# A change to a kernel

A Trainium2 kernel in Tile for eight cores. Each change is traced through the code before it is run; then its result is given, and at the end why.

## The inputs

From the reference program:

~~~python
kernel_name = 'mk_decoder_postln_d1_seqx_r4_1c490b'
~~~

The reference program's inputs, by name, type and shape, before any split over the cores:

~~~text
x: bfloat16 [16, 256, 512]
fside_S2_0: bfloat16 [256]
ctx_2048: bfloat16 [16, 256, 512]
L0_attn_w_norm: bfloat16 [512]
L0_attn_W_in: bfloat16 [2576, 512]
L0_attn_w_conv: bfloat16 [1024, 1, 4]
L0_attn_dt_bias: bfloat16 [16]
L0_attn_A_log: bfloat16 [16]
L0_attn_W_h2i: bfloat16 [1024, 16]
L0_attn_W_out: bfloat16 [512, 1024]
L0_xattn_k: bfloat16 [32, 512]
L0_ffn_W: bfloat16 [512, 512]
L0_ffn_b: bfloat16 [512]
L0_ffn_lora_A: bfloat16 [8, 16, 512]
L0_ffn_lora_B: bfloat16 [8, 512, 16]
L0_ffn_gate_w: bfloat16 [8, 512]
L0_ffn_gate_b: bfloat16 [8]
~~~

## The kernel

This version passes the check below.

~~~python
import numpy as np
import ml_dtypes
import concourse.tile as tile
import concourse.bass as bass
from concourse import mybir
BF = mybir.dt.bfloat16
F32 = mybir.dt.float32
U16 = mybir.dt.uint16
ALU = mybir.AluOpType
ACT = mybir.ActivationFunctionType
N_CORES = 8
def input_shard_spec():
    ax = ("core_a", "core_b", "hbm")
    return {"x": (ax, None, None), "ctx_2048": (ax, None, None)}
def _const_table():
    I = np.eye(128)
    J = I[::-1]
    bo = np.kron(np.eye(8), np.kron(np.ones((8, 8)), np.eye(2)))
    sel16 = np.zeros((128, 256))
    for h in range(16):
        sel16[h, h * 16:(h + 1) * 16] = 1.0
    selx = np.zeros((128, 8, 16))
    for c in range(8):
        selx[:64, c, 2 * c] = 1.0 / 64
        selx[64:, c, 2 * c + 1] = 1.0 / 64
    selT = np.zeros((128, 2, 16))
    for p in range(128):
        for t in range(2):
            selT[p, t, t * 8 + p // 16] = 1.0
    t = np.concatenate([I, selx.reshape(128, -1), selT.reshape(128, -1), J, bo, 2 * I, sel16, np.repeat(I, 2, axis=1)], axis=1)
    return t.astype(ml_dtypes.bfloat16)
def kernel(tc, ins, outs):
    nc = tc.nc
    out = outs[0]
    x_d, ctx_d = ins["x"], ins["ctx_2048"]
    tabn = _const_table()
    ncol = tabn.shape[1]
    tab_d = nc.inline_tensor(tabn, name="ctab")
    iota_d = nc.inline_tensor(np.tile(np.arange(8, dtype=np.float32), (128, 1)), name="iota8")
    kpad_d = nc.dram_tensor("kpad", [32, 640], BF)
    import contextlib
    es = contextlib.ExitStack()
    with es:
        wp = es.enter_context(tc.sbuf_pool(name="w", bufs=1))
        ps = es.enter_context(tc.psum_pool(name="ps", bufs=1))
        BUFS = dict(pj=3, cv=1, mm=1, acc=2, tr=1)
        TAG = dict(pbc="pj", pxi="pj", pz="pj", pdt="pj", pcv="cv", pyi="cv", pga="cv", pxt="mm", pxm="mm", pgr="mm", py="mm", pdr="mm", pgk="mm",
                   pY="pj", pr1="acc", po="acc", pf="pj")
        def psum(name, dt=F32, shape=(128, 512)):
            t = TAG.get(name, "tr")
            return ps.tile(list(shape), dt, name=name, tag=t, bufs=BUFS[t])
        krev = wp.tile([32, 640], BF, name="krev")
        nc.gpsimd.memset(krev[:], 0.0)
        grow = wp.tile([1, 136], BF, name="grow")
        nc.gpsimd.memset(grow[:], 0.0)
        warm = wp.tile([128, 512], BF, name="warm")
        nc.vector.memset(warm[:], 0.0)
        nc.scalar.preload_act_table_set("natural_log_exp_and_others")
        x_sb = wp.tile([128, 4, 512], BF, name="x_sb")
        def ldx(p):
            for b in range(2):
                nc.sync.dma_start(out=x_sb[b:128:2, 2 * p:2 * p + 2, :], in_=x_d[b, 128 * p:128 * p + 128, :].rearrange("(q t) d -> t q d", q=2))
        tab = wp.tile([128, ncol], BF, name="tab")
        wn = wp.tile([128, 512], BF, name="wn")
        WiT = wp.tile([128, 4, 2576], BF, name="WiT")
        Wi = ins["L0_attn_W_in"]
        def wi(a, n):
            nc.sync.dma_start_transpose(out=WiT[:, :, a:a + n], in_=Wi[a:a + n, :])
        ldx(0)
        ldx(1)
        nc.sync.dma_start(out=wn[:], in_=bass.AP(tensor=ins["L0_attn_w_norm"], offset=0, ap=[[0, 128], [1, 512]]))
        nc.sync.dma_start(out=tab[:, 0:288], in_=tab_d[:, 0:288])
        wi(2048, 528)
        dtb = wp.tile([16, 1], BF, name="dtb")
        nc.gpsimd.dma_start(out=dtb[:], in_=ins["L0_attn_dt_bias"][:].unsqueeze(1))
        alog = wp.tile([128, 2], BF, name="alog")
        for t in range(2):
            nc.gpsimd.dma_start(out=alog[:, t:t + 1], in_=bass.AP(tensor=ins["L0_attn_A_log"], offset=8 * t, ap=[[1, 8], [0, 16], [1, 1]]))
        wcv = wp.tile([128, 8, 4], BF, name="wcv")
        nc.gpsimd.dma_start(out=wcv[:], in_=ins["L0_attn_w_conv"].rearrange("(c p) o k -> p c (o k)", p=128))
        wi(1024, 256)
        wi(1280, 256)
        nc.sync.dma_start(out=tab[:, 288:ncol], in_=tab_d[:, 288:ncol])
        wi(1536, 256)
        wi(1792, 256)
        kraw = wp.tile([32, 512], BF, name="kraw")
        nc.sync.dma_start(out=kraw[:], in_=ins["L0_xattn_k"][:, :])
        wi(0, 512)
        wi(512, 512)
        wh = wp.tile([128, 8, 16], BF, name="wh")
        nc.sync.dma_start(out=wh[:], in_=ins["L0_attn_W_h2i"].rearrange("(c p) h -> p c h", p=128))
        ctx = wp.tile([128, 4, 512], BF, name="ctx")
        for b in range(2):
            nc.sync.dma_start(out=ctx[b:128:2], in_=ctx_d[b].rearrange("(q t) d -> t q d", q=4))
        WoT = wp.tile([128, 8, 512], BF, name="WoT")
        nc.sync.dma_start_transpose(out=WoT[:], in_=ins["L0_attn_W_out"][:, :])
        WfT = wp.tile([128, 4, 512], BF, name="WfT")
        GA = wp.tile([128, 4, 144], BF, name="GA")
        I = tab[:, 0:128]
        SELX = tab[:, 128:256].rearrange("p (c m) -> p c m", c=8)
        SELT = tab[:, 256:288].rearrange("p (c m) -> p c m", c=2)
        J = tab[:, 288:416]
        BO = tab[:, 416:544]
        I2 = tab[:, 544:672]
        SEL16 = tab[0:16, 672:928]
        IP = tab[:, 928:1184].rearrange("p (a b) -> p a b", b=2)
        nc.gpsimd.tensor_copy(out=krev[:, 0:512], in_=kraw[:, ::-1])
        nc.sync.dma_start(out=kpad_d[:, :], in_=krev[:])
        tp = es.enter_context(tc.sbuf_pool(name="tp", bufs=3))
        Tg = []
        for g in range(4):
            Tt = tp.tile([128, 8, 512], BF, name="T")
            Tg.append(Tt)
            nc.sync.dma_start(out=Tt[:],
                              in_=bass.AP(tensor=kpad_d, offset=g * 8 * 640, ap=[[1, 128], [640, 8], [1, 512]]))
            if g == 1:
                nc.sync.dma_start_transpose(out=WfT[:], in_=ins["L0_ffn_W"][:, :])
                nc.sync.dma_start_transpose(out=GA[:, :, 0:128], in_=ins["L0_ffn_lora_A"].rearrange("e r d -> (e r) d"))
                skip = wp.tile([128, 4], BF, name="skip")
                for q in range(4):
                    nc.sync.dma_start(out=skip[:, q:q + 1], in_=bass.AP(tensor=ins["fside_S2_0"], offset=64 * q, ap=[[1, 64], [0, 2], [1, 1]]))
                gw = wp.tile([8, 512], BF, name="gw")
                nc.sync.dma_start(out=gw[:], in_=ins["L0_ffn_gate_w"][:, :])
                brow = wp.tile([128, 512], BF, name="brow")
                nc.sync.dma_start(out=brow[:], in_=bass.AP(tensor=ins["L0_ffn_b"], offset=0, ap=[[0, 128], [1, 512]]))
                nc.sync.dma_start(out=grow[:, 128:136], in_=ins["L0_ffn_gate_b"][:].unsqueeze(0))
                lBn = wp.tile([128, 4, 8, 16], BF, name="lBn")
                for t in range(4):
                    nc.sync.dma_start(out=lBn[:, t], in_=ins["L0_ffn_lora_B"][:, t * 128:(t + 1) * 128, :].rearrange("e p r -> p e r"))
                iota = wp.tile([128, 8], F32, name="iota")
                nc.sync.dma_start(out=iota[:], in_=iota_d[:, :])
        ones = wp.tile([1, 128], BF, name="ones")
        nc.vector.memset(ones[:], 1.0)
        mhalf = wp.tile([128, 4], F32, name="mhalf")
        nc.gpsimd.memset(mhalf[:], -0.5)
        pwarm = psum("pwarm")
        for i in range(18):
            nc.tensor.matmul(pwarm[:], warm[:, 0:128], warm[:], start=True, stop=True)
        sp = es.enter_context(tc.sbuf_pool(name="s", bufs=2))
        xnT = wp.tile([128, 4, 2, 2, 128], BF, name="xnT")
        epsr = wp.tile([128, 1], F32, name="epsr")
        nc.vector.memset(epsr[:], 1.1920929e-07)
        def after(a, b):
            tc.add_manual_dep(a.ins, b.ins.name, mybir.DependencyInfo(mybir.DependencyClass.NoSync, mybir.DependencyReason.DATA), reason="order")
        last = {}
        def rms(p):
            ss = sp.tile([128, 2], F32, name="ss")
            pt = psum("ptx", BF, (128, 4, 2, 128))
            xws = []
            for l in range(2):
                junk = sp.tile([128, 512], BF, name="junk", tag="mine0", bufs=1)
                nc.scalar.activation(out=junk[:], in_=x_sb[:, 2 * p + l], func=ACT.Square, accum_out=ss[:, l:l + 1])
                xw = sp.tile([128, 512], BF, name="xw", tag="xx", bufs=4)
                nc.vector.tensor_tensor(out=xw[:], in0=x_sb[:, 2 * p + l], in1=wn[:], op=ALU.mult)
                xws.append(xw)
            lns = sp.tile([128, 2], F32, name="lns")
            nc.scalar.activation(out=lns[:], in_=ss[:], func=ACT.Ln, scale=1.0 / 512, bias=epsr[:])
            rst = sp.tile([128, 2], F32, name="rst")
            last["rms"] = nc.scalar.activation(out=rst[:], in_=lns[:], func=ACT.Exp, scale=-0.5)
            for l in range(2):
                xn = sp.tile([128, 512], BF, name="xn", tag="xx", bufs=4)
                nc.vector.tensor_scalar(out=xn[:], in0=xws[l][:], scalar1=rst[:, l:l + 1], scalar2=None, op0=ALU.mult)
                for kt in range(4):
                    nc.tensor.transpose(pt[:, kt, l], xn[:, kt * 128:(kt + 1) * 128], I)
            nc.vector.tensor_copy(out=xnT[:, :, p], in_=pt[:])
        wcv32 = wp.tile([128, 32], F32, name="wcv32")
        with tc.high_priority():
            rms(0)
        for i in range(4):
            nc.tensor.matmul(pwarm[:], warm[:, 0:128], warm[:], start=True, stop=True)
        rms(1)
        dtb32 = wp.tile([16, 1], F32, name="dtb32")
        nA = wp.tile([128, 2], F32, name="nA")
        dt16 = wp.tile([16, 512], BF, name="dt16")
        dA = wp.tile([128, 2, 2, 128, 2], F32, name="dA")
        def dt_all():
            nc.gpsimd.tensor_copy(out=dtb32[:], in_=dtb[:])
            after(nc.scalar.activation(out=nA[:], in_=alog[:], func=ACT.Exp), last["rms"])
            nc.gpsimd.tensor_scalar(out=nA[:], in0=nA[:], scalar1=-1.0, scalar2=None, op0=ALU.mult)
            pdt = psum("pdt", F32, (128, 512))
            for kt in range(4):
                nc.tensor.matmul(pdt[0:16, :], WiT[:, kt, 2048:2064], xnT[:, kt].rearrange("p a b t -> p (a b t)"), start=(kt == 0), stop=(kt == 3))
            dab = wp.tile([16, 512], F32, name="dab")
            nc.scalar.activation(out=dab[:], in_=pdt[0:16, :], func=ACT.Abs, bias=dtb32[:])
            nc.scalar.activation(out=dab[:], in_=dab[:], func=ACT.Exp, scale=-1.0)
            nc.scalar.activation(out=dab[:], in_=dab[:], func=ACT.Ln, bias=1.0)
            drl = wp.tile([16, 512], F32, name="drl")
            nc.vector.tensor_scalar(out=drl[:], in0=pdt[0:16, :], scalar1=dtb32[:], scalar2=0.0, op0=ALU.add, op1=ALU.max)
            nc.vector.tensor_tensor(out=dt16[:], in0=drl[:], in1=dab[:], op=ALU.add)
            for t in range(2):
                pd = psum("pdr")
                nc.tensor.matmul(pd[:], SEL16[:, t * 128:(t + 1) * 128], dt16[:], start=True, stop=True)
                last["dA"] = nc.scalar.activation(out=dA[:, t].rearrange("p a t b -> p (a t b)"), in_=pd[:], func=ACT.Exp, scale=nA[:, t:t + 1])
        dg = wp.tile([128, 128, 24], BF, name="dg")
        whT = wp.tile([16, 8, 128], BF, name="whT")
        def conv_setup():
            nc.gpsimd.tensor_copy(out=wcv32[:], in_=wcv[:].rearrange("p c k -> p (c k)"))
            wcp = wcv[:, 0:6].rearrange("p c k -> p (c k)").rearrange("p (a b) -> p a b", b=2)
            for h in range(2):
                qs = slice(64 * h, 64 * h + 64)
                nc.vector.tensor_tensor(out=dg[:, qs].rearrange("p m (a b) -> p m a b", b=2), in0=IP[:, qs].unsqueeze(2).broadcast_to([128, 64, 12, 2]),
                                        in1=wcp.unsqueeze(1).broadcast_to([128, 64, 12, 2]), op=ALU.mult)
            pw = psum("pw", BF, (128, 8, 128))
            for c in range(8):
                nc.tensor.transpose(pw[0:16, c], wh[:, c], I)
            nc.scalar.copy(out=whT[:], in_=pw[0:16])
        ctxT = wp.tile([128, 2, 4, 128, 2], BF, name="ctxT")
        ctxR = wp.tile([128, 2, 4, 128, 2], BF, name="ctxR")
        skip32 = wp.tile([128, 4], F32, name="skip32")
        nc.gpsimd.tensor_copy(out=skip32[:], in_=skip[:])
        BOs = wp.tile([128, 4, 128], BF, name="BOs")
        for q in range(4):
            nc.gpsimd.tensor_scalar(out=BOs[:, q], in0=BO, scalar1=skip32[:, q:q + 1], scalar2=None, op0=ALU.mult)
        def ctx_setup(p):
            pc = psum("pc", BF, (128, 4, 2, 128))
            for l in range(2):
                for kt in range(4):
                    nc.tensor.transpose(pc[:, kt, l], ctx[:, 2 * p + l, kt * 128:(kt + 1) * 128], I)
            nc.vector.tensor_copy(out=ctxT[:, p].rearrange("p k t b -> p (k t b)"), in_=pc[:].rearrange("p k l t -> p (k l t)"))
            for hf in range(2):
                pr = psum("pr")
                nc.tensor.matmul(pr[:], J, ctxT[:, p, 2 * hf:2 * hf + 2].rearrange("p k t b -> p (k t b)"), start=True, stop=True)
                nc.scalar.copy(out=ctxR[:, p, 2 * hf:2 * hf + 2].rearrange("p k t b -> p (k t b)"), in_=pr[:])
        lB = wp.tile([128, 512], BF, name="lB")
        def ffn_setup():
            pg = psum("pg", BF, (128, 4, 8))
            for kt in range(4):
                nc.tensor.transpose(pg[:, kt], gw[:, kt * 128:(kt + 1) * 128], tab[0:8, 0:8])
            nc.vector.tensor_copy(out=GA[:, :, 128:136], in_=pg[:])
            pl = psum("pl", BF, (128, 4, 128))
            for t in range(4):
                nc.tensor.transpose(pl[:, t], lBn[:, t].rearrange("p e r -> p (e r)"), I)
            nc.vector.tensor_copy(out=lB[:], in_=pl[:].rearrange("p a b -> p (a b)"))
        xiS = wp.tile([128, 8, 518], BF, name="xiS")
        nc.gpsimd.memset(xiS[:, :, 0:6], 0.0)
        hst = [wp.tile([128, 2, 128, 2], F32, name=f"hst{p}") for p in range(2)]
        kvp = es.enter_context(tc.sbuf_pool(name="kvp", bufs=1))
        st = es.enter_context(tc.sbuf_pool(name="st", bufs=4))
        def layernorm(pb, dst, split=False):
            s6 = st.tile([128, 6], F32, name="s6")
            nc.vector.bn_stats(out=s6[:], in_=pb[:])
            mv = st.tile([128, 2], F32, name="mv")
            nc.vector.bn_aggr(out=mv[:], in_=s6[:])
            rs = st.tile([128, 1], F32, name="rs")
            nc.vector.tensor_scalar(out=rs[:], in0=mv[:, 1:2], scalar1=1e-5, scalar2=None, op0=ALU.add)
            rs2 = st.tile([128, 1], F32, name="rs2")
            nc.gpsimd.tensor_tensor(out=rs2[:], in0=rs[:], in1=mhalf[:, 0:1], op=ALU.pow)
            if split:
                nc.vector.tensor_scalar(out=dst[:, 0:256], in0=pb[:, 0:256], scalar1=mv[:, 0:1], scalar2=rs2[:], op0=ALU.subtract, op1=ALU.mult)
            nm = st.tile([128, 1], F32, name="nm")
            (nc.gpsimd if split else nc.vector).tensor_scalar(out=nm[:], in0=mv[:, 0:1], scalar1=rs2[:], scalar2=-1.0, op0=ALU.mult, op1=ALU.mult)
            h = 256 if split else 0
            nc.scalar.activation(out=dst[:, h:], in_=pb[:, h:], func=ACT.Identity, scale=rs2[:], bias=nm[:])
        def mamba(p):
            xn = xnT[:, :, p].rearrange("p k l t -> p k (l t)")
            BC = []
            for which in range(2):
                pb = psum("pbc", F32, (128, 2, 256))
                for t in range(2):
                    c0 = 2064 + which * 256 + t * 128
                    for kt in range(4):
                        nc.tensor.matmul(pb[:, t], WiT[:, kt, c0:c0 + 128], xn[:, kt], start=(kt == 0), stop=(kt == 3))
                sb = sp.tile([128, 2, 256], BF, name=f"bc{which}")
                nc.scalar.copy(out=sb[:], in_=pb[:])
                BC.append(sb)
            if p == 0:
                dt_all()
                conv_setup()
            pxm = psum("pxm")
            xsl = []
            o0 = 256 * p
            for c2 in range(4):
                pb = psum("pxi", F32, (128, 2, 256))
                for j in range(2):
                    c0 = 1024 + (c2 + 4 * j) * 128
                    for kt in range(4):
                        nc.tensor.matmul(pb[:, j], WiT[:, kt, c0:c0 + 128], xn[:, kt], start=(kt == 0), stop=(kt == 3))
                nc.scalar.copy(out=xiS[:, c2::4, 6 + o0:262 + o0], in_=pb[:])
                xs = sp.tile([128, 2, 256], BF, name="xs", bufs=4)
                xsl.append(xs)
                npe = 2 if c2 < 2 else 1
                pv = psum("pcv", F32, (128, 2, 256))
                for j in range(npe):
                    for k in range(4):
                        nc.tensor.matmul(pv[:, j], dg[:, :, (c2 + 4 * j) * 4 + k], xiS[:, c2 + 4 * j, o0 + 2 * k:o0 + 2 * k + 256], start=(k == 0), stop=(k == 3))
                silus = [nc.scalar.activation(out=xs[:, 0:npe], in_=pv[:, 0:npe], func=ACT.Silu)]
                if npe == 1:
                    c = c2 + 4
                    ca = sp.tile([128, 256], F32, name="ca")
                    nc.vector.tensor_scalar(out=ca[:], in0=xiS[:, c, o0:o0 + 256], scalar1=wcv32[:, c * 4:c * 4 + 1], scalar2=None, op0=ALU.mult)
                    for k in range(1, 4):
                        nc.vector.scalar_tensor_tensor(out=ca[:], in0=xiS[:, c, o0 + 2 * k:o0 + 2 * k + 256], scalar=wcv32[:, c * 4 + k:c * 4 + k + 1],
                                                       in1=ca[:], op0=ALU.mult, op1=ALU.add)
                    silus.append(nc.scalar.activation(out=xs[:, 1], in_=ca[:], func=ACT.Silu))
                if p == 0:
                    for a in silus:
                        after(a, last["dA"])
            for c in range(8):
                nc.tensor.matmul(pxm[0:16, 0:256], SELX[:, c], xsl[c % 4][:, c // 4], start=(c == 0), stop=(c == 7))
            g16 = sp.tile([16, 256], BF, name="g16")
            nc.vector.tensor_tensor(out=g16[:], in0=pxm[0:16, 0:256], in1=dt16[:, 256 * p:256 * p + 256], op=ALU.mult)
            pgr = psum("pgr", F32, (128, 2, 256))
            for t in range(2):
                nc.tensor.matmul(pgr[:, t], SEL16[:, t * 128:(t + 1) * 128], g16[:], start=True, stop=True)
            u = sp.tile([128, 2, 256], F32, name="u", bufs=1)
            nc.vector.tensor_tensor(out=u[:], in0=pgr[:], in1=BC[0][:], op=ALU.mult)
            for t in range(2):
                for b in range(2):
                    init = 0.0 if p == 0 else hst[0][:, t, 127, b:b + 1]
                    nc.vector.tensor_tensor_scan(out=hst[p][:, t, :, b], data0=dA[:, t, p, :, b], data1=u[:, t].rearrange("p (t b) -> p t b", b=2)[:, :, b],
                                                 initial=init, op0=ALU.mult, op1=ALU.add)
            hc = sp.tile([128, 2, 256], BF, name="hc")
            nc.vector.tensor_tensor(out=hc[:], in0=hst[p][:].rearrange("p a t b -> p a (t b)"), in1=BC[1][:], op=ALU.mult)
            py = psum("py")
            for t in range(2):
                nc.tensor.matmul(py[0:16, 0:256], SELT[:, t], hc[:, t], start=(t == 0), stop=(t == 1))
            y16 = sp.tile([16, 256], BF, name="y16")
            nc.scalar.copy(out=y16[:], in_=py[0:16, 0:256])
            zs = sp.tile([128, 8, 256], BF, name="zs")
            yz = zs
            for c2 in range(4):
                pb = psum("pz", F32, (128, 2, 256))
                for j in range(2):
                    c0 = (c2 * 2 + j) * 128
                    for kt in range(4):
                        nc.tensor.matmul(pb[:, j], WiT[:, kt, c0:c0 + 128], xn[:, kt], start=(kt == 0), stop=(kt == 3))
                a = nc.scalar.activation(out=zs[:, 2 * c2:2 * c2 + 2], in_=pb[:], func=ACT.Silu)
                if p == 0:
                    after(a, last["dA"])
            for c2 in range(4):
                pyi = psum("pyi", F32, (128, 2, 256))
                for j in range(2):
                    nc.tensor.matmul(pyi[:, j], whT[:, c2 * 2 + j], y16[:], start=True, stop=True)
                nc.vector.tensor_tensor(out=yz[:, 2 * c2:2 * c2 + 2], in0=pyi[:], in1=zs[:, 2 * c2:2 * c2 + 2], op=ALU.mult)
            vs = []
            for l in range(2):
                pr = psum("pr1")
                nc.tensor.matmul(pr[:], I2, x_sb[:, 2 * p + l], start=True, stop=False)
                for c in range(8):
                    nc.tensor.matmul(pr[:], yz[:, c, l * 128:(l + 1) * 128], WoT[:, c], start=False, stop=(c == 7))
                v = sp.tile([128, 512], BF, name=f"v{l}")
                layernorm(pr, v[:])
                vs.append(v)
            return vs
        def prep(q, v):
            p, l = q // 2, q % 2
            pt = psum("pvt", BF, (128, 4, 128))
            for kt in range(4):
                nc.tensor.transpose(pt[:, kt], v[:, kt * 128:(kt + 1) * 128], I)
            vT = sp.tile([128, 4, 64, 2], BF, name="vT")
            nc.scalar.copy(out=vT[:].rearrange("p k t b -> p (k t b)"), in_=pt[:].rearrange("p k t -> p (k t)"))
            return vT
        def mkkv(q, vT):
            p, l = q // 2, q % 2
            kv = kvp.tile([128, 4, 8, 128], BF, name="kv", bufs=2)
            for mb in range(4):
                i0 = vT[:, mb].rearrange("p (h i) b -> p h i b", i=8).unsqueeze(3).broadcast_to([128, 8, 8, 8, 2])
                i1 = ctxT[:, p, mb, 64 * l:64 * l + 64].rearrange("p (h j) b -> p h j b", j=8).unsqueeze(2).broadcast_to([128, 8, 8, 8, 2])
                nc.vector.tensor_tensor(out=kv[:, mb].rearrange("p h (i j b) -> p h i j b", i=8, j=8), in0=i0, in1=i1, op=ALU.mult)
            return kv
        def skip_term(q, v):
            w = sp.tile([128, 512], BF, name="wsk", tag="xx", bufs=4)
            nc.gpsimd.tensor_tensor(out=w[:], in0=v[:], in1=ctx[:, q], op=ALU.mult)
            pg = psum("pgk")
            nc.tensor.matmul(pg[:], BOs[:, q], w[:], start=True, stop=True)
            s = sp.tile([128, 512], BF, name="sk")
            nc.vector.tensor_tensor(out=s[:], in0=pg[:], in1=ctx[:, q], op=ALU.mult)
            nc.gpsimd.tensor_tensor(out=s[:], in0=s[:], in1=v[:], op=ALU.add)
            return s
        def conv(q, kv, hg, P):
            p, l = q // 2, q % 2
            Y = sp.tile([128, 4, 4, 128], BF, name="Y")
            for h4 in range(4):
                h = hg * 4 + h4
                py = psum("pY", F32, (128, 4, 128))
                for d in range(4):
                    nc.tensor.matmul(py[:, d:4], Tg[q][:, h, 384 - 128 * d:512 - 128 * d], kv[:, 0:4 - d, h], start=(d == 0), stop=(d == 3))
                nc.scalar.copy(out=Y[:, :, h4], in_=py[:])
            for lb in range(4):
                t0 = 64 * l + 32 * hg
                in1 = ctxR[:, p, lb, t0:t0 + 32].rearrange("p (h i) b -> p h i b", i=8).unsqueeze(3).broadcast_to([128, 4, 8, 8, 2])
                nc.vector.tensor_tensor(
                    out=P[:, lb, :, 64 * hg:64 * hg + 64].rearrange("p i (h j b) -> p h i j b", h=4, b=2),
                    in0=Y[:, lb].rearrange("p h (i j b) -> p h i j b", i=8, j=8), in1=in1, op=ALU.mult)
        def isum(q, sv, P):
            for lp in range(2):
                ls = slice(2 * lp, 2 * lp + 2)
                for n in (4, 2):
                    (nc.gpsimd if n == 4 and q < 3 else nc.vector).tensor_tensor(out=P[:, ls, 0:n], in0=P[:, ls, 0:n], in1=P[:, ls, n:2 * n], op=ALU.add)
            po = psum("po")
            for lb in range(4):
                for i in range(2):
                    nc.tensor.matmul(po[:, lb * 128:(lb + 1) * 128], P[:, lb, i], J, start=(lb == 0 and i == 0), stop=False)
            nc.tensor.matmul(po[:], I, sv[:], start=False, stop=True)
            o = sp.tile([128, 512], BF, name="x3", tag="xx", bufs=4)
            layernorm(po, o[:], split=(q == 3))
            return o
        def ffn1(q, x3):
            pt = psum("pt3", BF, (128, 4, 128))
            for kt in range(4):
                nc.tensor.transpose(pt[:, kt], x3[:, kt * 128:(kt + 1) * 128], I)
            x3T = sp.tile([128, 4, 128], BF, name="x3T")
            nc.scalar.copy(out=x3T[:], in_=pt[:])
            pga = psum("pga")
            for kt in range(4):
                nc.tensor.matmul(pga[:, 0:136], x3T[:, kt], GA[:, kt, 0:136], start=(kt == 0), stop=False)
            nc.tensor.matmul(pga[:, 0:136], ones[:], grow[:], start=False, stop=True)
            pf = psum("pf")
            x3b = sp.tile([128, 512], BF, name="x3b")
            nc.gpsimd.tensor_tensor(out=x3b[:], in0=x3[:], in1=brow[:], op=ALU.add)
            for kt in range(4):
                nc.tensor.matmul(pf[:], x3T[:, kt], WfT[:, kt], start=(kt == 0), stop=False)
            nc.tensor.matmul(pf[:], I, x3b[:], start=False, stop=False)
            return pga, pf
        def ffn2(q, pga, pf):
            lg = st.tile([128, 8], F32, name="lg")
            nc.vector.tensor_copy(out=lg[:], in_=pga[:, 128:136])
            mx = st.tile([128, 8], F32, name="mx")
            nc.vector.max(out=mx[:], in_=lg[:])
            ix = st.tile([128, 8], U16, name="ix")
            nc.vector.max_index(out=ix[:], in_max=mx[:], in_values=lg[:])
            ixf = st.tile([128, 2], F32, name="ixf")
            nc.vector.tensor_copy(out=ixf[:], in_=ix[:, 0:2])
            df = st.tile([128, 1], F32, name="df")
            nc.vector.tensor_tensor(out=df[:], in0=mx[:, 0:1], in1=mx[:, 1:2], op=ALU.subtract)
            th = st.tile([128, 1], F32, name="th")
            nc.scalar.activation(out=th[:], in_=df[:], func=ACT.Tanh, scale=0.5)
            ga = st.tile([128, 8], F32, name="ga")
            nc.vector.tensor_scalar(out=ga[:], in0=iota[:], scalar1=ixf[:, 0:1], scalar2=0.5, op0=ALU.is_equal, op1=ALU.mult)
            gb = st.tile([128, 8], F32, name="gb")
            nc.vector.tensor_scalar(out=gb[:], in0=iota[:], scalar1=ixf[:, 1:2], scalar2=0.5, op0=ALU.is_equal, op1=ALU.mult)
            gp = st.tile([128, 8], F32, name="gp")
            nc.vector.tensor_tensor(out=gp[:], in0=ga[:], in1=gb[:], op=ALU.add)
            gd = st.tile([128, 8], F32, name="gd")
            nc.vector.tensor_tensor(out=gd[:], in0=ga[:], in1=gb[:], op=ALU.subtract)
            gs = st.tile([128, 8], F32, name="gs")
            nc.vector.scalar_tensor_tensor(out=gs[:], in0=gd[:], scalar=th[:], in1=gp[:], op0=ALU.mult, op1=ALU.add)
            xa = sp.tile([128, 8, 16], BF, name="xa")
            nc.vector.tensor_tensor(out=xa[:], in0=pga[:, 0:128].rearrange("p (e r) -> p e r", e=8), in1=gs[:].unsqueeze(2).broadcast_to([128, 8, 16]), op=ALU.mult)
            pxt = psum("pxt", BF, (128, 128))
            nc.tensor.transpose(pxt[:], xa[:].rearrange("p e r -> p (e r)"), I)
            xaT = sp.tile([128, 128], BF, name="xaT")
            nc.scalar.copy(out=xaT[:], in_=pxt[:])
            nc.tensor.matmul(pf[:], xaT[:], lB[:], start=False, stop=True)
            mine = sp.tile([128, 512], BF, name="mine", tag=f"mine{q % 2}", bufs=1)
            layernorm(pf, mine[:], split=(q == 3))
            with tc.high_priority():
                inc = cc.remote_dma_broadcast_einops(outg[q], mine[:], remote_sem=cc.sems[q], repeat="R p f -> S p R f")
            cc.wait_inc(cc.sems[q], inc, acquire=[outg[q]])
            for b in range(2):
                nc.sync.dma_start(out=out.rearrange("(r b) (q t) d -> b q t r d", b=2, t=64)[b, q], in_=outg[q][b:128:2])
        def newP():
            return kvp.tile([128, 4, 8, 128], BF, name="P", bufs=2)
        v0 = mamba(0)
        ctx_setup(0)
        vT0 = prep(0, v0[0])
        vT1 = prep(1, v0[1])
        v1 = mamba(1)
        kv0 = mkkv(0, vT0)
        kv1 = mkkv(1, vT1)
        ctx_setup(1)
        P0, P1 = newP(), newP()
        conv(0, kv0, 0, P0)
        conv(0, kv0, 1, P0)
        sv0 = skip_term(0, v0[0])
        sv1 = skip_term(1, v0[1])
        conv(1, kv1, 0, P1)
        vT2 = prep(2, v1[0])
        vT3 = prep(3, v1[1])
        kv2 = mkkv(2, vT2)
        conv(1, kv1, 1, P1)
        x30 = isum(0, sv0, P0)
        kv3 = mkkv(3, vT3)
        P2, P3 = newP(), newP()
        conv(2, kv2, 0, P2)
        conv(2, kv2, 1, P2)
        x31 = isum(1, sv1, P1)
        sv2 = skip_term(2, v1[0])
        sv3 = skip_term(3, v1[1])
        conv(3, kv3, 0, P3)
        ffn_setup()
        conv(3, kv3, 1, P3)
        x32 = isum(2, sv2, P2)
        x33 = isum(3, sv3, P3)
        og0 = wp.tile([128, 4, 2576], BF, name="og0", tag="WiT")
        og0v = og0[:].rearrange("p a b -> p (a b)")[:, 0:8192].rearrange("p (t r f) -> p t r f", t=2, r=8)
        og1 = wp.tile([128, 8, 518], BF, name="og1", tag="xiS")
        og2 = wp.tile([128, 8, 512], BF, name="og2", tag="WoT")
        outg = [og0v[:, 0], og0v[:, 1], og1[:].rearrange("p a b -> p (a b)")[:, 0:4096].rearrange("p (r f) -> p r f", r=8), og2[:]]
        with tc.collective(replica_groups=[list(range(8))], shared_outs=outg, sems=4) as cc:
            f0 = ffn1(0, x30)
            f1 = ffn1(1, x31)
            ffn2(0, *f0)
            f2 = ffn1(2, x32)
            ffn2(1, *f1)
            f3 = ffn1(3, x33)
            ffn2(2, *f2)
            ffn2(3, *f3)
~~~

## The check

Each version is built for the chip and then run in the instruction-level simulator with its race detector on. The run must end, and the outputs must be finite and agree with the reference within bounds. A version can fail by a data race, a semaphore race, a deadlock, NaN or inf, wrong values, a read of memory that it has not written, or a refusal by the build. The simulator fills memory that was never written with NaN and refuses most reads of bytes that still belong to an earlier tile. Tile gives a tile its slot at its first write; tiles of one tag take their slots in the order in which the code first writes them, while other ready work may be reordered; a deadlock over slots is found when the kernel is built.

## Change 1, to the kernel above

~~~diff
--- before.py
+++ after.py
@@ -3,12 +3,22 @@
 import concourse.tile as tile
 import concourse.bass as bass
 from concourse import mybir
+from concourse.libnrt import TRN2_NUM_CORES_PER_NODE, PhysicalAddress, get_dma_mask_from_physical, logical_to_physical_core_id
 BF = mybir.dt.bfloat16
 F32 = mybir.dt.float32
 U16 = mybir.dt.uint16
 ALU = mybir.AluOpType
 ACT = mybir.ActivationFunctionType
 N_CORES = 8
+def _gather_plan(node_id_4):
+    phys = [logical_to_physical_core_id(lg, node_id_4, trn_type="TRN2") for lg in range(TRN2_NUM_CORES_PER_NODE)]
+    plan = {}
+    for lg, ps in enumerate(phys):
+        first = lg - lg % N_CORES
+        pd = phys[first]
+        total = sum(get_dma_mask_from_physical(phys[first + r], pd).bit_count() for r in range(N_CORES))
+        plan[ps] = (lg % N_CORES, pd, get_dma_mask_from_physical(ps, pd), total)
+    return plan
 def input_shard_spec():
     ax = ("core_a", "core_b", "hbm")
     return {"x": (ax, None, None), "ctx_2048": (ax, None, None)}
@@ -412,6 +422,17 @@
                 nc.tensor.matmul(pf[:], x3T[:, kt], WfT[:, kt], start=(kt == 0), stop=False)
             nc.tensor.matmul(pf[:], I, x3b[:], start=False, stop=False)
             return pga, pf
+        plans = [_gather_plan(0), _gather_plan(1)]
+        n_arms = TRN2_NUM_CORES_PER_NODE * (1 if plans[0] == plans[1] else 4)
+        def send(q, mine, cc):
+            for arm in tc.SwitchCoreId([mybir.EngineType.Pool], n=n_arms):
+                rank, pd, mask, total = plans[arm.node_id_4 & 1][arm.pa.phys]
+                to = PhysicalAddress.from_phys(pd)
+                cc.remote_dma_fused([bass.RemoteDMATransfer(
+                    dma_engine_mask=mask, srcs=[mine[:]], dsts=[bass.Dst(outg[q][:, rank], rid=to.rid, pnc=to.pnc, write_sem=cc.sems[q].sem)],
+                    alu_op=bass.HOSTGEN_ALU_COPY)])
+                if rank == 0:
+                    cc.wait_inc(cc.sems[q], total, acquire=[outg[q]])
         def ffn2(q, pga, pf):
             lg = st.tile([128, 8], F32, name="lg")
             nc.vector.tensor_copy(out=lg[:], in_=pga[:, 128:136])
@@ -445,8 +466,7 @@
             mine = sp.tile([128, 512], BF, name="mine", tag=f"mine{q % 2}", bufs=1)
             layernorm(pf, mine[:], split=(q == 3))
             with tc.high_priority():
-                inc = cc.remote_dma_broadcast_einops(outg[q], mine[:], remote_sem=cc.sems[q], repeat="R p f -> S p R f")
-            cc.wait_inc(cc.sems[q], inc, acquire=[outg[q]])
+                send(q, mine, cc)
             for b in range(2):
                 nc.sync.dma_start(out=out.rearrange("(r b) (q t) d -> b q t r d", b=2, t=64)[b, q], in_=outg[q][b:128:2])
         def newP():
~~~

### Trace

1. The hunks, in order.
 - Imports: helpers for physical core ids and DMA engine masks.
 - `_gather_plan`: for each logical core, keyed by physical id, it stores rank `lg % 8`, the physical id `pd` of the group's first core, the engine mask from that core to `pd`, and `total`, the sum of the eight mask bit counts.
 - `send`: a Pool switch over core ids. Each arm sends `mine` into `outg[q][:, rank]` on core `pd`, with `cc.sems[q]` as write semaphore. Only the arm with rank 0 calls `cc.wait_inc`.
 - `ffn2`: the broadcast and the unconditional wait are removed, and `send` is called under high priority. The two output DMAs stay. No tag, pool or PSUM bank is altered.

2. The removed pair comes first. Formerly `remote_dma_broadcast_einops(outg[q], mine[:], ..., repeat="R p f -> S p R f")` delivered every core's `mine` to every receiver, and `cc.wait_inc(cc.sems[q], inc, acquire=[outg[q]])` stood in every core's stream. Each core therefore filled all eight rank slices of its own `outg[q]` before the output DMA. Two things go: the arrival of data on seven cores, and the wait on those seven cores.

3. Plan values. For lg=0, `first`=0 and rank=0, with destination phys[0]. For lg=3, `first`=0 and rank=3, again with destination phys[0]. For lg=7, rank=7 and destination phys[0]; lg=8 begins a new group with rank 0 and destination phys[8]. Within the group that runs, all eight sends go to one core, and the eight rank slices on that core are disjoint. No two senders overlap.

4. Does the semaphore count match on rank 0? `total` adds `get_dma_mask_from_physical(phys[first + r], pd).bit_count()` over r=0..7, and each sender uses the mask from that same function. If each selected engine posts one increment, the sum equals what arrives. The Trainium skill describes each participating engine's last descriptor as a strongly ordered +1 that lands after that engine's data, and says that for HWDGE the issuing sequencer writes the remainder up to 16. How the fused remote form increments is left out of the printed lines. Each q has its own semaphore, `cc.sems[q]`, so increments of q=1 cannot satisfy the wait for q=0. No fault can be established here.

5. Could the wait on rank 0 stall the group? Rank 0's own transfer precedes `cc.wait_inc` in its arm. Ranks 1 to 7 have no wait in their arms and run through q=0, 1, 2, 3. Rank 0's Pool may sit at q=0 until all eight have sent, but no printed peer computation needs a result from rank 0. The receiver's readiness signal belongs to the collective context and is not printed. No printed cycle of waits exists.

6. Operands of the transfer. `mine` is [128, 512] BF. For q=0, `og0v[:, 0]` is [128, 8, 512] and the slice `[:, rank]` is [128, 512]. For q=2 the view takes 4096 of 8×518=4144 elements and is again [128, 8, 512]; q=3 has [128, 8, 512] directly. For q=1, `og0v[:, 1]` occupies elements 4096 to 8191 of 4×2576=10304. Shapes and bounds agree. The `bass.Dst` and `RemoteDMATransfer` fields cannot be checked from the printed lines.

7. `mine` is reused: tags `mine0` and `mine1` have one buffer each, so q=2 rewrites the bytes of q=0. Does the send still hold them? The source is passed as `srcs=[mine[:]]` to an operation of the collective, and Tile tracks accesses of traced operations. No line shows the source hidden from tracking.

8. Now the readers. After `send`, outside any arm, stands: `nc.sync.dma_start(out=out.rearrange(...)[b, q], in_=outg[q][b:128:2])`, for b=0 and b=1. This is executed by all eight cores. On rank 0 all slices have arrived after the wait. Who writes these bytes on rank 3? For q=0, the sends from lg=0 to lg=7 all name phys[0]; none names phys[3]. There is no local copy of `mine` into `outg` either. The same holds for q=1, 2 and 3 and for ranks 1 to 7.

9. What do those bytes hold on rank 3? `og0` is declared with `tag="WiT"`, `og1` with `tag="xiS"` and `og2` with `tag="WoT"`, in pool `wp` with `bufs=1`. They take over the slots of the projection weights, the conv input and the output weights. On rank 0 the remote writes replace that content. On rank 3 the first 8192 elements per partition of the og0 slot still hold transposed `Wi` data, because no write under the name og0 ever lands. The sync DMA for q=0, b=0 reads even partitions of that region across all eight rank slices.

10. Is any guard on the read? The test `if rank == 0` encloses only `cc.wait_inc`; the output DMA is not conditional. Even if the builder takes the acquire in one arm as the tile's write for every core, that gives no bytes on the seven others. The simulator refuses a read of bytes that still belong to an earlier tile, which is precisely this access. Were it let through, seven cores would store weights in `out`, a wrong result if their outputs are compared.

11. Switch size: `n_arms` is the node's core count, or four times that, and `send` is traced four times. That is a large program, but no printed limit refuses it. `plans[arm.node_id_4 & 1]` covers both parities.

12. Weighing. The first certain fault is the output DMA of q=0 on ranks 1 to 7, which reads `outg[0]` where no core has written it and the slot still holds WiT. It depends on no schedule. Wrong values would follow only if that read were tolerated, and a pass would need both tolerance and a comparison of rank 0 alone. The increment count and the builder's view of the arms remain unprinted risks. The forecast is a refused read of another tile's data.

Verdict before the run: it reads memory that it has not written, or goes out of bounds (chance of passing: 24 in 100).

### Result

The version read memory that it had not written, or went out of bounds.

~~~text
concourse.bass_interp.WorkerFailure: Worker process crashed during simulation: 2 (exit code 1), 3 (exit code 1), 4 (exit code 1), 6 (exit code 1), 7 (exit code 1), 8 (exit code 1)
Worker 2 raised RuntimeError: Attempt to read data for sbuf tensor og0_1260 (id: 172) accessed memory that's potentially conflicting with
- WiT_110 (line 75, id: 12)
(The other workers' errors are in this exception's `raised`, and on stderr.)
~~~

## Trying a fix

Steps 8 to 10 found this fault: worker 2's refused read of `og0_1260`, conflicting with `WiT_110`, is the unconditional output DMA on a core that no send targets. The repair must confine those reads to the rank 0 arm, where the arrivals are counted; all four q share the slip.

~~~diff
--- before.py
+++ after.py
@@ -434,4 +434,6 @@
                 if rank == 0:
                     cc.wait_inc(cc.sems[q], total, acquire=[outg[q]])
+                    for b in range(2):
+                        nc.gpsimd.dma_start(out=out.rearrange("(r b) (q t) d -> b q t r d", b=2, t=64)[b, q], in_=outg[q][b:128:2])
         def ffn2(q, pga, pf):
             lg = st.tile([128, 8], F32, name="lg")
@@ -468,6 +470,4 @@
             with tc.high_priority():
                 send(q, mine, cc)
-            for b in range(2):
-                nc.sync.dma_start(out=out.rearrange("(r b) (q t) d -> b q t r d", b=2, t=64)[b, q], in_=outg[q][b:128:2])
         def newP():
             return kvp.tile([128, 4, 8, 128], BF, name="P", bufs=2)
~~~

Only the destination core now reads `outg[q]`, after its arm's count, so no core reads old `WiT` bytes. The DMAs move to Pool because the switch names only that engine; the peers' sends of q need nothing from rank 0's output, so no cycle is printed. The main risk is that the check also wants `out` on the seven other cores, which would now stay unwritten. The meaning of `total` also remains untested. Chance of passing: 52 in 100.

The patched version passed the check.

The run confirms that keeping the output reads in the rank 0 arm passes with all four sends kept; the patched version was not run on a chip. The patch cures the fault. It leaves `out` unwritten on the seven other cores, and the check accepts that. It gives up one overlap: on rank 0 the Pool queue now waits for the count of each q before it issues the two DMAs, which holds later Pool work; formerly they were on the sync queue. The move to Pool was not tested alone.

## Why change 1 failed

The earlier push broadcast filled all eight slices on every core, which protected the output DMA in the passing kernel.

The deciding rule is the check's refusal of an earlier tile's bytes, as the message shows. A reader after the join waits for the largest count over the arms, and the join pads the arms that announced less, so on the seven other cores nothing held the read back.

By the code, a chip would store the stale contents of `WiT` (q=0 and 1), `xiS` (q=2) and `WoT` (q=3) into `out` on seven cores; who consumes those copies is not printed (not run).

The trace in hindsight. Steps 8 to 10 decided it and hold.

Step 5 is false in "Rank 0's Pool may sit at q=0 until all eight have sent": in the failing version `cc.wait_inc` holds no engine; later accesses to `outg[q]` wait for the count, there the output DMAs on the sync queue. In the patched version those DMAs are on Pool, so Pool does wait there. Step 2 makes the same slip where it says that the old `cc.wait_inc` "stood in every core's stream": the call executes nothing, and what waited on each core was the output DMA.

Step 4 left the increments of the fused send open, step 6 the fields of the transfer, step 7 the tracking of `mine`, and step 11 the switch size; these rested on unprinted lines. The patched version keeps the transfer, `total` and `n_arms`, so the check accepts them there. On a chip they are not run. No second fault was claimed, and none showed.

To carry over. When an all-to-all push becomes a gather to one core, list for each core who writes the receive buffer, and check that every later read of it runs only on cores where the bytes that it reads have been written; a wait declared in one arm does not confine a read after the join.
